# A change to a kernel

A Trainium2 kernel in Tile for eight cores. Each change is traced through the code before it is run; then its result is given, and at the end why.

## The inputs

From the reference program:

~~~python
kernel_name = 'mk_cond_resid_d2_seqx_r2_4241dc'
~~~

The reference program's inputs, by name, type and shape, before any split over the cores:

~~~text
x: bfloat16 [64, 128, 512]
cond_2048: bfloat16 [64, 1024]
L0_cond_W_in: bfloat16 [2048, 512]
L0_cond_W_conv: bfloat16 [1024, 1, 4]
L0_cond_b_conv: bfloat16 [1024]
L0_cond_ln_g: bfloat16 [1024]
L0_cond_ln_b: bfloat16 [1024]
L0_cond_W_xproj: bfloat16 [48, 1024]
L0_cond_W_dt: bfloat16 [16, 16]
L0_cond_b_dt: bfloat16 [16]
L0_cond_A_log: bfloat16 [16]
L0_cond_D: bfloat16 [1024]
L0_cond_W_out: bfloat16 [512, 1024]
L1_cond_q_weight: bfloat16 [512, 512]
L1_cond_k_weight: bfloat16 [512, 512]
L1_cond_v_weight: bfloat16 [512, 512]
L1_cond_w_weight: bfloat16 [512, 512]
L1_cond_u_weight: bfloat16 [512, 512]
~~~

## The kernel

This version passes the check below. Parts that the changes do not touch are left out, as marked.

~~~python
import numpy as np
import ml_dtypes
import concourse.bass as bass
from concourse import mybir, dve_ops
BF = mybir.dt.bfloat16
F32 = mybir.dt.float32
AF = mybir.ActivationFunctionType
ALU = mybir.AluOpType
AX = mybir.AxisListType
NB, T, DM, DI, DS = 8, 128, 512, 1024, 16
NT = 8
NH = 16
ACT_STEPS = [4, 6, 8, 10, 12, 14]
UB_PARTS = [slice(0, 4), slice(5, 10, 2), slice(11, 16, 2)]
def input_shard_spec():
    c = ("core_a", "core_b", "hbm")
    return {"x": (c, None, None), "cond_2048": (c, None)}
def _consts():
    p = np.arange(128)
    cols = {}
    cols["ident"] = np.eye(128)
    cols["mb"] = (p[:, None] % 8 == np.arange(8)[None]).astype(np.float32)
    cols["mt"] = (p[:, None] // 8 == np.arange(16)[None]).astype(np.float32)
    cols["gm"] = (p[:, None] // 16 == np.arange(8)[None]).astype(np.float32)
    cols["od"] = (p[:, None] % 16 == np.arange(16)[None]).astype(np.float32)
    sel = np.zeros((128, 128))
    sel[:8] = (np.arange(8)[:, None] == p[None] % 8)
    cols["sel"] = sel
    tb = np.zeros((128, 2, 128))
    for g in range(4):
        for b in range(8):
            tb[32 * g + b] = (p % 8 == b) & ((g == 0) | (p // 8 == g - 1))
    tb[8] = 1
    tb[32:, 1] = 0
    cols["tb"] = tb.reshape(128, 256)
    oh = np.zeros((128, 128))
    oh[:16] = (np.arange(16)[:, None] == p[None] % 16)
    cols["ohT"] = oh
    e = np.zeros((128, 4, 128))
# ... lines 40 to 49 left out
class _Clock:
    def __init__(self):
        self.free = dict(vector=0.0, scalar=0.0, gpsimd=0.0, tensor=0.0)
        self.cur, self.last = 0.0, None
    def begin(self, at):
        self.cur, self.last = at, None
    def op(self, e, cost):
        start = max(self.free[e], self.cur if e != self.last else 0.0)
        end = start + cost
        self.free[e] = end
        self.cur = max(self.cur, end + (150 if e != "tensor" else 250))
        self.last = e
        return end
class _Eng:
    def __init__(self, eng, name, clk):
        self._e, self._n, self._c = eng, name, clk
    def __getattr__(self, attr):
        f = getattr(self._e, attr)
        if attr.startswith("dma"):
            return f
        def call(*a, **k):
            o = k.get("out", a[0] if a else None)
            n = 1
            for v in o.shape[1:]:
                n *= v
            if self._n == "tensor":
                c = max(27.0, n * 0.513 + 3)
            elif self._n == "scalar":
                c = 60 + 0.833 * n + 95 * (("scale" in k) + ("bias" in k) + ("accum_out" in k))
            elif self._n == "gpsimd":
                c = 505.0 if ALU.pow in a else (170 + 1.5 * n if attr == "tensor_scalar" else 100 + 1.95 * n)
            else:
# ... lines 82 to 85 left out
def kernel(tc, ins, outs):
# ... lines 87 to 90 left out
    W = {k[3:]: v for k, v in ins.items() if k.startswith("L")}
    clk = _Clock()
    V, S, G, PE = [_Eng(getattr(nc, n), n, clk) for n in ("vector", "scalar", "gpsimd", "tensor")]
    es = ExitStack()
    with es:
        cp = es.enter_context(tc.sbuf_pool(name="cp", bufs=1))
        sp = es.enter_context(tc.sbuf_pool(name="sp", bufs=2))
# ... lines 98 to 100 left out
        py = es.enter_context(tc.psum_pool(name="py", bufs=1))
        pw = es.enter_context(tc.psum_pool(name="pw", bufs=2))
        dp = es.enter_context(tc.tile_pool(name="dp", bufs=1, space=bass.MemoryType.DRAM))
        def PW():
            return pw.tile([128, 512], F32, name="w")
        carr, off = _consts()
        ct = cp.tile([128, carr.shape[1]], BF, name="ct")
        C = {k: ct[:, a:b] for k, (a, b) in off.items()}
        ident, mb, mt, gm, od = C["ident"], C["mb"], C["mt"], C["gm"], C["od"]
# ... lines 110 to 112 left out
        def load_x(i):
            xrow[i] = sg3.tile([128, 512], BF, name="xrow", bufs=4)
            nc.sync.dma_start(xrow[i][:], x[:, 16 * i:16 * i + 16, :].rearrange("b t m -> t b m"))
        def trans_x(i):
            st8[i]["xTi"] = sp.tile([128, 4, 128], BF, name="xTi", bufs=3)
            nc.sync.dma_start_transpose(st8[i]["xTi"][:], xrow[i][:])
        winT = cp.tile([128, 4, 2 * DI], BF, name="winT")
        win = W["cond_W_in"]
        wxT = cp.tile([128, 8, 48], BF, name="wxT")
        condt = cp.tile([8, 1024], BF, name="condt")
        wcv = cp.tile([128, 8, 4], BF, name="wcv")
        lng = cp.tile([128, 8], BF, name="lng")
        lnb = cp.tile([128, 8], BF, name="lnb")
        gb2 = cp.tile([2, 1024], BF, name="gb2")
        bcv = cp.tile([128, 8], BF, name="bcv")
        ab = cp.tile([16, 2], BF, name="ab")
        wxd = sg3.tile([16, 1024], BF, name="wxd", tag="xnb")
        wdtT = cp.tile([16, 16], BF, name="wdtT")
        Drep = cp.tile([128, 1024], BF, name="Drep")
        load_x(0)
        def win_t(h):
            nc.sync.dma_start_transpose(winT[:, :, h * 512:(h + 1) * 512], win[h * 512:(h + 1) * 512, :])
# ... lines 135 to 154 left out
        zer = cp.tile([128, 16], F32, name="zer")
        V.memset(zer[:], 0.0)
        onep = cp.tile([128, 1], F32, name="onep")
        V.memset(onep[:], 1.0)
        g0 = sg3.tile([128, 1024], F32, name="g")
        V.memset(g0[:], 0.0)
        nhalf = cp.tile([128, 1], F32, name="nhalf")
        phalf = cp.tile([128, 1], F32, name="phalf")
        V.memset(nhalf[:], -0.5)
        V.memset(phalf[:], 0.5)
        dcv = cp.tile([128, 4, 8, 128], BF, name="dcv")
        dg = cp.tile([128, 8, 128], BF, name="dg")
        idb = ident.unsqueeze(1).to_broadcast([128, 8, 128])
        R = cp.tile([128, 8, 51], BF, name="R")
        Rr = cp.tile([128, 8, 100], BF, name="Rr")
        SR = cp.tile([128, 100], F32, name="SR")
        a01 = cp.tile([128, 1], F32, name="a01")
        bdt = cp.tile([128, 1], F32, name="bdt")
        bc = lambda ap, n: ap.unsqueeze(2).to_broadcast([128, 8, n])
        tb2 = cp.tile([128, 1024], BF, name="tb2")
        tembT = cp.tile([128, 8, 8], BF, name="tembT")
        def setup_bias():
            pt = pw.tile([128, 1024], BF, name="w")
# ... lines 178 to 180 left out
            cs = cp.tile([128, 8, 4], F32, name="cs")
# ... lines 182 to 185 left out
            tbT = s1.tile([128, 8, 4, 32], BF, name="tbT", tag="xw")
# ... lines 187 to 190 left out
            pt = pw.tile([128, 1024], BF, name="w")
# ... lines 192 to 194 left out
        def setup_conv():
            for k in range(4):
                V.tensor_tensor(dcv[:, k, :, :], idb, wcv[:, :, k:k + 1].to_broadcast([128, 8, 128]), ALU.mult)
        def setup_stats():
# ... lines 199 to 201 left out
            wxc = cp.tile([128, 8, 48], BF, name="wxc")
# ... lines 203 to 214 left out
            SRm = cp.tile([128, 51], F32, name="SRm")
# ... lines 216 to 227 left out
        def gen_xT(i):
            d = st8[i]
            if i > 0:
                return
            pt = pw.tile([128, 1024], BF, name="w")
            for k in range(4):
                PE.transpose(pt[:, k * 128:(k + 1) * 128], xrow[i][:, k * 128:(k + 1) * 128], ident)
            xTi = sp.tile([128, 4, 128], BF, name="xTi", bufs=3)
            S.copy(xTi[:], pt[:, 0:512].rearrange("p (k t) -> p k t", k=4))
            d["xTi"] = xTi
        def gen_A1(i):
            d = st8[i]
            E = V if i == 0 else G
            tbs = C["tb"][:, 0:128] if i == 0 else C["tb"][:, 128:256]
            gen_xT(i)
            xr = sp.tile([128, 8, 152], BF, name="xr")
            if i == 0:
                G.memset(xr[:, :, 0:24], 0.0)
            else:
                S.copy(xr[:, :, 0:24], xrp[0][:, :, 128:152])
            xrp[0] = xr
            yield 0, 1, False
            xTi = d["xTi"]
            for hf in range(2):
                p = PW()
                for q in range(4):
                    a = hf * 4 + q
                    o = p[:, q * 128:(q + 1) * 128]
                    for k in range(4):
                        PE.matmul(o, winT[:, k, a * 128:(a + 1) * 128], xTi[:, k, :], start=k == 0, stop=k == 3)
                    if q == 1:
                        yield 460, 0, True
                S.copy(xr[:, hf * 4:hf * 4 + 4, 24:152], p[:].rearrange("p (q t) -> p q t", q=4))
                yield 460, hf, False
            xc = sp.tile([128, 8, 128], BF, name="xc")
            sq = s1.tile([128, 8, 128], BF, name="sq")
            for hf in range(2):
                p = PW()
                for q in range(4):
                    a = hf * 4 + q
                    o = p[:, q * 128:(q + 1) * 128]
                    for k in range(4):
                        s0 = 24 - 8 * (3 - k)
                        PE.matmul(o, dcv[:, k, a, :], xr[:, a, s0:s0 + 128], start=k == 0, stop=False)
                    PE.matmul(o, tb2[:, a * 128:(a + 1) * 128], tbs, start=False, stop=True)
                    if q == 1:
                        yield 460, 0, True
                hs = slice(hf * 4, hf * 4 + 4)
                S.activation(xc[:, hs, :], p[:].rearrange("p (q t) -> p q t", q=4), AF.Silu)
                if i == 0:
                    V.tensor_tensor(sq[:, hs, :], xc[:, hs, :], xc[:, hs, :], ALU.mult)
                else:
                    S.activation(sq[:, hs, :], xc[:, hs, :], AF.Square)
                yield 560, 2 * hf, False
            ps = PW()
            for a in range(8):
                PE.matmul(ps[:, 0:51], xc[:, a, :], R[:, a, :], start=a == 0, stop=a == 7)
            for a in range(8):
                PE.matmul(ps[:, 64:66], sq[:, a, :], Rr[:, a, 48:50], start=a == 0, stop=a == 7)
            s = sp.tile([128, 66], F32, name="s")
            S.copy(s[:, 0:51], ps[:, 0:51])
            S.copy(s[:, 64:66], ps[:, 64:66])
            d.update(xc=xc, s=s)
            yield 450, 1, False
        def gen_gate(i):
            d = st8[i]
            gt = sp.tile([128, 8, 128], BF, name="gt")
# ... lines 295 to 307 left out
        def gen_A2(i):
            d = st8[i]
            E = V if i == 0 else G
            xc, s = d["xc"], d["s"]
            w = sp.tile([128, 64], F32, name="wk")
# ... lines 313 to 320 left out
            bcd = sp.tile([128, 48], F32, name="bcd")
            E.tensor_scalar(bcd[:], s[:, 0:48], rstd, 0.0, ALU.mult, ALU.add)
            E.tensor_tensor(bcd[:], bcd[:], SR[:, 51:99], ALU.add)
            vc = sp.tile([128, 2, 8, 16], BF, name="vc")
# ... lines 325 to 328 left out
            ms = sp.tile([128, 2], BF, name="ms")
# ... lines 330 to 335 left out
            ad = sp.tile([128, 16], F32, name="ad")
            cT = sp.tile([128, 16], F32, name="cT")
# ... lines 338 to 340 left out
            pm = pw.tile([128, 1024], BF, name="w")
            PE.transpose(pm[0:2, 0:128], ms[:], ident)
            msT = sp.tile([2, 128], BF, name="msT")
# ... lines 344 to 353 left out
            P = sp.tile([128, 16], F32, name="P")
            V.tensor_tensor_scan(P[:], ad[:], zer[:], Pprev[0], ALU.mult, ALU.add)
            Pprev[0] = P[:, 15:16]
            iP = sp.tile([128, 16], F32, name="iP")
            V.reciprocal(iP[:], P[:])
            w2 = sp.tile([128, 16, 8], BF, name="w2")
# ... lines 360 to 362 left out
            xn = sp.tile([128, 1024], BF, name="xn")
# ... lines 364 to 372 left out
            vb = sp.tile([128, 8, 16], BF, name="vb")
# ... lines 374 to 379 left out
            bdp = sp.tile([128, 16], F32, name="bdp")
            S.copy(bdp[:], pi[:, 0:16])
            ubt = sp.tile([128, 16], F32, name="ubt")
            S.copy(ubt[:], pi[:, 16:32])
            E.tensor_tensor(bdp[:], bdp[:], bcd[:, 0:16], ALU.mult)
            vu = sp.tile([128, 8, 16], BF, name="vu")
            E.tensor_tensor(vu[:], bdp[:].unsqueeze(1).to_broadcast([128, 8, 16]),
                            mb.unsqueeze(2).to_broadcast([128, 8, 16]), ALU.mult)
            ub = sp.tile([128, 16, 128], BF, name="ub")
            hi = sp.tile([128, 16], F32, name="hi")
            lo = sp.tile([128, 16], F32, name="lo")
            cb = sp.tile([128, 16, 8], BF, name="cb")
            parts = [slice(0, 4), slice(4, 8), slice(8, 12), slice(12, 16)] if i == 0 else UB_PARTS
            for q, ts in enumerate(parts):
# ... lines 394 to 397 left out
                if q == 0:
                    G.tensor_scalar(hi[:], iP[:], 10.0, 0.0, ALU.mult, ALU.add)
                    G.tensor_scalar(lo[:], iP[:], -10.0, 0.0, ALU.mult, ALU.add)
                    G.tensor_tensor(ubt[:], ubt[:], iP[:], ALU.mult)
                    G.tensor_tensor(cT[:], cT[:], P[:], ALU.mult)
                    G.tensor_tensor(cb[:], cT[:].unsqueeze(2).to_broadcast([128, 16, 8]),
                                    gm.unsqueeze(1).to_broadcast([128, 16, 8]), ALU.mult)
            yield 30, 0, False
            xnD = s1.tile([128, 1024], BF, name="xnD")
            dr = sp.tile([128, 128], BF, name="dr")
            S.activation(dr[:], ident, AF.Copy, scale=rstd)
            d.update(ubt=ubt, ub=ub, hi=hi, lo=lo, cb=cb, xn=xn, xnD=xnD, dr=dr)
        gcur = [g0]
        is_a = lambda i, t: i > 0 and t in ACT_STEPS
        us = {}
        xnb = {}
        def load_xnb(i, t):
            xnb[(i, t)] = sg3.tile([128, 1024], BF, name="xnb")
            nc.sync.dma_start(xnb[(i, t)][:], xn_d[i % 2][8 * t:8 * t + 8, :].unsqueeze(1).broadcast_to([8, 16, 1024]))
        def emit_ua(i, t):
            u = sp.tile([128, 1024], F32, name="ua", tag="big")
            S.activation(u[:], xnb.pop((i, t))[:], AF.Copy, scale=st8[i]["ubt"][:, t:t + 1])
            us[(i, t)] = u
        def emit_u(i, t):
            if t >= 16:
                i, t = i + 1, t - 16
            if i >= NT or (i, t) in us or is_a(i, t):
                return
            d = st8[i]
            u = pu.tile([128, 1024], F32, name="u")
            for hf in range(2):
                PE.matmul(u[:, hf * 512:(hf + 1) * 512], d["ub"][:, t, :], d["xn"][:, hf * 512:(hf + 1) * 512],
                          start=True, stop=True)
            us[(i, t)] = u
        def emit_y(i, t, g):
            d = st8[i]
            if t == 0:
                d["y"] = py.tile([128, 8, 128], F32, name="y")
            y = d["y"]
            gv = g[:].bitcast(BF).rearrange("p (j two) -> p j two", two=2)
            for a in range(8):
                PE.matmul(y[:, a, 8 * t:8 * t + 8], gv[:, a * 128:(a + 1) * 128, 1], d["cb"][:, t, :],
                          start=t == 0 and a % 4 == 0, stop=False, skip_group_check=True)
        def emit_D(i):
            d = st8[i]
            for a in range(8):
                PE.matmul(d["y"][:, a, :], d["xnD"][:, a * 128:(a + 1) * 128], d["dr"][:], start=False, stop=True,
                          skip_group_check=True)
        def emit_yg(i):
            d = st8[i]
            yg = s1.tile([128, 8, 128], BF, name="yg")
            V.tensor_tensor(yg[:], d["y"][:], d["gt"][:], ALU.mult)
            d["yg"] = yg
        from itertools import chain
        class Fill:
            def __init__(self):
                self.gens, self.held, self.named = [], None, {}
            def add(self, g, at=99):
                self.gens.insert(at, [g, 0.0, False])
            def extend(self, key, g):
                old = self.named.get(key)
                for e in self.gens:
                    if e[0] is old:
                        e[0] = self.named[key] = chain(old, g)
                        return
                self.named[key] = g
                self.add(g, 1)
            def until(self, key, cond):
                while not cond():
                    self._run(self.held or [e for e in self.gens if e[0] is self.named[key]][0])
            def _run(self, e):
                clk.begin(e[1])
                try:
                    _, delay, hold = next(e[0])
                except StopIteration:
                    if e in self.gens:
                        self.gens.remove(e)
                    self.held = None
                    return
                e[1] = 0.0 if hold else clk.cur + (3000 if delay >= 4 else 0)
                self.held = e if hold else None
                e[2] = hold is None
            def fill(self, until):
                while clk.free["tensor"] < until:
                    e = self.held
                    if e is None:
                        now = max(clk.free["tensor"], clk.free["vector"] - 1500)
                        dn = clk.free["vector"] + 300
                        ready = [g for g in self.gens if g[1] <= (dn if g[2] else now)]
                        if not ready:
                            nxt = min([g[1] for g in self.gens if not g[2]], default=until)
                            if nxt >= until:
                                break
                            clk.free["tensor"] = nxt
                            continue
                        e = ready[0]
                    self._run(e)
            def finish(self, g):
                while any(e[0] is g for e in self.gens):
                    self._run(self.held or [e for e in self.gens if e[0] is g][0])
            def drain(self):
                while self.gens:
                    e = self.held or min(self.gens, key=lambda e: e[1])
                    clk.free["tensor"] = max(clk.free["tensor"], e[1])
                    self._run(e)
        F = Fill()
        FILL = 1050
        woT = cp.tile([128, 8, 512], BF, name="woT")
        lw = {n: cp.tile([128, 4, 512], BF, name=f"l{n}T") for n in "qkvuw"}
        s1rep = cp.tile([128, 512], BF, name="s1rep")
        qkdc = cp.tile([128, 4, 8], F32, name="qkdc")
        vrep = cp.tile([128, 512], BF, name="vrep")
        udw = cp.tile([128, 512], BF, name="udw")
        winv = cp.tile([128, 512], BF, name="winv")
        wdr = cp.tile([128, 8, 512], BF, name="wdr")
        flags = set()
        xn_d = [dp.tile([128, 1024], BF, name=f"xn_d{q}") for q in range(2)]
        wd_d = dp.tile([8, 512], BF, name="wd_d")
        def load_L1():
            nc.sync.dma_start_transpose(woT[:], W["cond_W_out"][:, :])
            for n in "qkvuw":
                nc.sync.dma_start_transpose(lw[n][:], W[f"cond_{n}_weight"][:, :])
        def gen_L1():
            cT2 = cp.tile([128, 8, 8], BF, name="cT2")
            G.tensor_tensor(cT2[:], tembT[:], tembT[:], ALU.mult)
            s2rep = s1.tile([128, 512], BF, name="s2rep", tag="sk")
            for q, dst in ((0, s1rep), (1, s2rep)):
                p = PW()
                PE.matmul(p[:], sel, condt[:, q * 512:(q + 1) * 512], start=True, stop=True)
                S.copy(dst[:], p[:])
                yield 220, 0, False
            rq = cp.tile([128, 5, 32], F32, name="rq")
            for j, n in enumerate("qkvuw"):
                w2 = sp.tile([128, 4, 512], BF, name="wsq", tag="big")
                for h in range(2):
                    S.activation(w2[:, 2 * h:2 * h + 2, :], lw[n][:, 2 * h:2 * h + 2, :], AF.Square)
                    yield 0, 0, False
                a0 = 0 if n in "qkv" else 4
                pq = PW()
                for o in range(4):
                    for k in range(4):
                        PE.matmul(pq[:, o * 8:o * 8 + 8], w2[:, k, o * 128:(o + 1) * 128], cT2[:, a0 + k, :], start=k == 0, stop=k == 3)
                S.copy(rq[:, j, :], pq[:, 0:32])
                yield 400, 0, False
            G.tensor_scalar(rq[:], rq[:], 1e-8, 0.0, ALU.add, ALU.add)
            G.tensor_tensor(rq[:, 0, :], rq[:, 0, :], rq[:, 1, :], ALU.mult)
            S.activation(rq[:], rq[:], AF.Sqrt)
            rr = cp.tile([128, 5, 32], F32, name="rr")
            yield 0, 0, False
            V.reciprocal(rr[:], rq[:])
            yield 0, 0, False
            G.tensor_scalar(qkdc[:].rearrange("p o b -> p (o b)"), rr[:, 0, :], 32.0 ** -0.5, 0.0, ALU.mult, ALU.add)
            G.tensor_tensor(rr[:, 3, :], rr[:, 3, :], rq[:, 4, :], ALU.mult)
            wds = cp.tile([128, 32], BF, name="wds")
            G.tensor_copy(wds[:], rr[:, 4, :])
            p = PW()
            for o in range(4):
                PE.matmul(p[0:8, o * 128:(o + 1) * 128], wds[:, o * 8:o * 8 + 8], ident, start=True, stop=True)
            wdb = sp.tile([8, 512], BF, name="wdb", tag="qt")
            S.copy(wdb[:], p[0:8, :])
            nc.sync.dma_start(wd_d[:], wdb[:])
            nc.sync.dma_start(wdr[:].rearrange("p b o -> p (b o)"),
                              wd_d[:].rearrange("b o -> (b o)").unsqueeze(0).broadcast_to([128, 4096]))
            yield 200, 0, False
            for src, dst in ((rr[:, 2, :], vrep), (rr[:, 3, :], udw), (rq[:, 4, :], winv)):
                rep = sp.tile([128, 4, 16, 8], BF, name="rep", tag="qt")
                G.tensor_copy(rep[:], src.rearrange("p (o b) -> p o b", o=4).unsqueeze(2).to_broadcast([128, 4, 16, 8]))
                yield 0, 0, False
                p = PW()
                for o in range(4):
                    PE.matmul(p[:, o * 128:(o + 1) * 128], rep[:, o, :, :].rearrange("p t b -> p (t b)"), ident, start=True, stop=True)
                S.copy(dst[:], p[:])
                flags.add(["vrep", "udw", "winv"][[id(vrep), id(udw), id(winv)].index(id(dst))])
                if dst is vrep:
                    G.tensor_tensor(vrep[:], vrep[:], s2rep[:], ALU.mult)
                yield 260, 0, False
        qT = cp.tile([128, 4, NB, T], BF, name="qT")
        kT = cp.tile([128, 4, NB, T], BF, name="kT")
        vbm = cp.tile([128, NB, 512], BF, name="vbm")
        bbm = cp.tile([128, NB, 512], BF, name="bbm")
        v_d = dp.tile([T, NB, 512], BF, name="v_d")
        b_d = dp.tile([T, NB, 512], BF, name="b_d")
        def gen_E(i):
            d = st8[i]
            last = i == NT - 1
            E = V if last else G
            p = PW()
            PE.matmul(p[:], ident, xrow[i][:], start=True, stop=False)
            for a in range(8):
                PE.matmul(p[:], d["yg"][:, a, :], woT[:, a, :], start=False, stop=a == 7)
                if a in (2, 5):
                    yield 700, 0, True
            d["wo"] = True
            x1 = sp.tile([128, 512], BF, name="x1")
            S.copy(x1[:], p[:])
            xs = s1.tile([128, 512], F32, name="xs")
            E.tensor_tensor(xs[:], x1[:], s1rep[:], ALU.mult)
            yield 430, 2, False
            w = sp.tile([128, 8], F32, name="wk2")
            jk = s1.tile([128, 512], BF, name="jk")
# ... lines 598 to 600 left out
            E.tensor_scalar(v1, nm, nm, e2, ALU.mult, ALU.subtract)
            E.tensor_scalar(v1, v1, -1.0, 0.0, ALU.mult, ALU.max)
            E.tensor_scalar(v1, v1, 1e-5, 0.0, ALU.add, ALU.add)
            G.tensor_tensor(rs, v1, nhalf[:], ALU.pow)
            E.tensor_tensor(nb, nm, rs, ALU.mult)
            yield 0, 3, False
            xl = s1.tile([128, 512], BF, name="xl")
            S.activation(xl[:], xs[:], AF.Identity, bias=nb, scale=rs)
            xlT = sp.tile([128, 4, 128], BF, name="xlT")
            yield 0, 0, False
            if last:
                pt = pw.tile([128, 1024], BF, name="w")
                for k in range(4):
                    PE.transpose(pt[:, k * 128:(k + 1) * 128], xl[:, k * 128:(k + 1) * 128], ident)
                S.copy(xlT[:], pt[:, 0:512].rearrange("p (k t) -> p k t", k=4))
            else:
                nc.sync.dma_start_transpose(xlT[:], xl[:])
            yield 0, 4, False
            tb = slice(16 * i, 16 * i + 16)
            while "vrep" not in flags:
                yield 0, 4, False
            p = PW()
            for k in range(4):
                PE.matmul(p[:], xlT[:, k, :], lw["v"][:, k, :], start=k == 0, stop=k == 3)
                if k == 1:
                    yield 430, 0, True
            vs = sp.tile([128, 512], BF, name="vs")
            if last:
                V.tensor_tensor(vs[:], p[:], vrep[:], ALU.mult)
            else:
                S.copy(vs[:], p[:])
                G.tensor_tensor(vs[:], vs[:], vrep[:], ALU.mult)
            yield 0, 0, False
            nc.sync.dma_start(v_d[tb, :, :].rearrange("t b o -> (t b) o"), vs[:])
            vT = sp.tile([128, 4, 128], BF, name="vT")
            if last:
                pt = pw.tile([128, 1024], BF, name="w")
                for k in range(4):
                    PE.transpose(pt[:, k * 128:(k + 1) * 128], vs[:, k * 128:(k + 1) * 128], ident)
                S.copy(vT[:], pt[:, 0:512].rearrange("p (k t) -> p k t", k=4))
            else:
                nc.sync.dma_start_transpose(vT[:], vs[:])
            yield 430, 0, False
            for n, dst in (("q", qT), ("k", kT)):
                p = PW()
                for o in range(4):
                    for k in range(4):
                        PE.matmul(p[:, o * 128:(o + 1) * 128], lw[n][:, k, o * 128:(o + 1) * 128], xlT[:, k, :],
                                  start=k == 0, stop=k == 3)
                    if o == 1:
                        yield 450, 0, True
                if n == "q":
                    qt = sp.tile([128, 512], BF, name="qt")
                    S.copy(qt[:], p[:])
                    for o in range(4):
                        G.tensor_tensor(dst[:, o, :, tb].rearrange("p b t -> p t b"),
                                        qt[:, o * 128:(o + 1) * 128].rearrange("p (t b) -> p t b", b=8),
                                        qkdc[:, o, :].unsqueeze(1).to_broadcast([128, 16, 8]), ALU.mult)
                else:
                    for o in range(4):
                        S.copy(dst[:, o, :, tb].rearrange("p b t -> p t b"),
                               p[:, o * 128:(o + 1) * 128].rearrange("p (t b) -> p t b", b=8))
                yield 450, 0, False
            nc.sync.dma_start(vbm[tb, :, :], v_d[tb, :, :])
            d.update(x1=x1, vT=vT)
            if not last:
                F.extend("Eb", gen_Eb(i))
        def gen_Eb(i):
            d = st8[i]
            tb = slice(16 * i, 16 * i + 16)
            E = V if i == NT - 1 else G
            x1, vT = d["x1"], d["vT"]
            while "winv" not in flags:
                yield 0, 4, False
            p = PW()
            for k in range(4):
                PE.matmul(p[:], vT[:, k, :], lw["u"][:, k, :], start=k == 0, stop=k == 3)
                if k == 1:
                    yield 430, 0, True
            sk = s1.tile([128, 512], F32, name="sk")
            S.copy(sk[:], p[:])
            xw = s1.tile([128, 512], F32, name="xw")
            G.tensor_tensor(xw[:], x1[:], winv[:], ALU.mult)
            yield 0, 0, False
            bs = sp.tile([128, 512], BF, name="bs")
            E.tensor_tensor(sk[:], sk[:], udw[:], ALU.mult)
            E.tensor_tensor(bs[:], sk[:], xw[:], ALU.add)
            yield 0, 0, False
            nc.sync.dma_start(b_d[tb, :, :].rearrange("t b o -> (t b) o"), bs[:])
            yield 0, 4, False
            nc.sync.dma_start(bbm[tb, :, :], b_d[tb, :, :])
            yield 430, 0, False
        mpad = [cp.tile([128, 4, 32], BF, name=f"mpad{j}") for j in range(2)]
        at_st = [dict() for _ in range(NB)]
        def attn_S(b):
            mp = mpad[b % 2]
            for r2 in range(2):
                p = pu.tile([128, 2, 4, 128], F32, name="u")
                for o in range(4):
                    for rr in range(2):
                        r = r2 * 2 + rr
                        PE.matmul(p[:, rr, o, :], qT[32 * r:32 * r + 32, o, b, :], kT[32 * r:32 * r + 32, o, b, :],
                                  start=True, stop=True)
                V.tensor_reduce(mp[:, 2 * r2:2 * r2 + 2, 0:4], p[:], AX.X, ALU.max, negate=True)
        def attn_mT(b):
            pt = pw.tile([128, 1024], BF, name="w")
            PE.transpose(pt[:, 0:128], mpad[b % 2][:].rearrange("p r c -> p (r c)"), ident)
            mT = sp.tile([128, 128], BF, name="mT")
            S.copy(mT[:], pt[:, 0:128])
            at_st[b]["mT"] = mT
        def attn_T(b):
            mT = at_st[b]["mT"]
            PT = sp.tile([128, 4, 4, 128], BF, name="PT", tag="big")
            for r2 in range(2):
                p = pu.tile([128, 2, 4, 128], F32, name="u")
                for o in range(4):
                    for z in range(2):
                        for rr in range(2):
                            r = r2 * 2 + rr
                            rs = slice(32 * r, 32 * r + 32)
                            if z == 0:
                                PE.matmul(p[:, rr, o, :], kT[rs, o, b, :], qT[rs, o, b, :], start=True, stop=False)
                            else:
                                PE.matmul(p[:, rr, o, :], C["eh"][rs, o * 128:(o + 1) * 128], mT[rs, :], start=False, stop=True)
                S.activation(PT[:, 2 * r2:2 * r2 + 2, :, :], p[:], AF.Exp)
            at_st[b]["PT"] = PT
        def attn_V(b):
            PT = at_st[b]["PT"]
            pv = py.tile([128, 8, 128], F32, name="y")
            pvv = pv[:].rearrange("p a t -> p (a t)")
            for h in range(NH):
                o, r = h // 4, h % 4
                PE.matmul(pvv[:, h * 32:(h + 1) * 32], PT[:, r, o, :], vbm[:, b, h * 32:(h + 1) * 32], start=True, stop=True)
                PE.matmul(pvv[:, 512 + h:513 + h], PT[:, r, o, :], ones[:, 0:1], start=True, stop=True)
            rc = sp.tile([128, 16], F32, name="rc")
            V.reciprocal(rc[:], pvv[:, 512:528])
            at = sp.tile([128, 16, 32], BF, name="at", tag="vs")
            V.tensor_tensor(at[:], pvv[:, 0:512].rearrange("p (h d) -> p h d", h=16),
                            rc[:].unsqueeze(2).to_broadcast([128, 16, 32]), ALU.mult)
            at_st[b]["at"] = at
        def attn_aT(b):
            pt = pw.tile([128, 1024], BF, name="w")
            atf = at_st[b]["at"][:].rearrange("p h d -> p (h d)")
            for k in range(4):
                PE.transpose(pt[:, k * 128:(k + 1) * 128], atf[:, k * 128:(k + 1) * 128], ident)
            aT = sp.tile([128, 4, 128], BF, name="aT", tag="vT")
            S.copy(aT[:], pt[:, 0:512].rearrange("p (k t) -> p k t", k=4))
            at_st[b]["aT"] = aT
        def attn_W(b):
            aT = at_st[b]["aT"]
            p = PW()
            PE.matmul(p[:], ident, bbm[:, b, :], start=True, stop=False)
            for k in range(4):
                PE.matmul(p[:], aT[:, k, :], lw["w"][:, k, :], start=False, stop=k == 3)
            fin = sp.tile([128, 512], BF, name="fin", tag="bs")
            V.tensor_tensor(fin[:], p[:], wdr[:, b, :], ALU.mult)
            at_st[b]["fin"] = fin
        def run_all(g):
            for _ in g:
                pass
        ENG = mybir.EngineType
        with tc.manual_schedule(engines={ENG.PE, ENG.DVE, ENG.Activation, ENG.Pool, ENG.SP}):
# ... lines 763 to 765 left out
            for _ in range(5):
                next(gA)
            setup_stats()
            run_all(gA)
            run_all(gen_A2(0))
            trans_x(1)
            load_L1()
# ... lines 773 to 775 left out
            emit_u(0, 1)
            gA1 = {1: gen_A1(1)}
            ur, dend = {}, 0.0
            gA2, gg = {}, {0: gen_gate(0)}
            F.add(gg[0])
            F.add(gA1[1])
            for i in range(NT):
                d = st8[i]
                G.tensor_tensor(d["xnD"][:], d["xn"][:], Drep[:], ALU.mult)
                if i + 2 < NT:
                    load_x(i + 2)
                if i > 0 and i + 1 < NT:
                    F.finish(gA1[i + 1])
                    gA2[i + 1] = gen_A2(i + 1)
                    F.add(gA2[i + 1], 0)
                if i > 0:
                    for z in ACT_STEPS[:3]:
                        load_xnb(i, z)
                late, tile0 = None, clk.free["vector"]
                for t in range(16):
                    g = sg3.tile([128, 1024], F32, name="g")
                    clk.begin(ur.get((i, t), 0.0))
                    V.custom_op(dve_ops.TENSOR_ADD_SAT, out=g[:], in0=gcur[0][:], in1=us[(i, t)][:],
                                s0=d["hi"][:, t:t + 1], s1=d["lo"][:, t:t + 1])
                    done = clk.free["vector"]
                    gcur[0] = g
                    if t == 0 and i > 0:
                        if i > 1:
                            F.until("E", lambda: "wo" in st8[i - 2])
                        clk.begin(dend)
                        emit_yg(i - 1)
                        F.extend("E", gen_E(i - 1))
                        gg[i] = gen_gate(i)
                        F.add(gg[i], 2)
                    if t == 3 and i > 0 and i + 2 < NT:
                        gA1[i + 2] = gen_A1(i + 2)
                        F.add(gA1[i + 2])
                    if i == 0 and t == 2:
                        F.add(gen_L1())
                    if i == 0 and t == 7:
                        F.finish(gA1[1])
                        gA2[1] = gen_A2(1)
                        F.add(gA2[1], 0)
                        gA1[2] = gen_A1(2)
                        F.add(gA1[2])
                    if t == 2 and i + 2 < NT:
                        trans_x(i + 2)
                    if t == 14 and i + 1 < NT:
                        F.finish(gA2[i + 1])
                    if is_a(i, t + 3):
                        clk.begin(done - 1256)
                        emit_ua(i, t + 3)
                        ur[(i, t + 3)] = clk.cur
                    if is_a(i, t - 1):
                        nx = [z for z in ACT_STEPS if z > t - 1][2:3]
                        if nx:
                            load_xnb(i, nx[0])
                    clk.begin(done)
                    if t == 15:
                        F.finish(gg[i])
                        clk.begin(done)
                        emit_y(i, t, g)
                        emit_D(i)
                        dend = clk.cur
                        emit_u(i, t + 2)
                        ur[(i + 1, 1)] = clk.cur
                    else:
                        emit_u(i, t + 2)
                        if not is_a(i, t + 2):
                            ur[(i, t + 2) if t < 14 else (i + 1, t - 14)] = clk.cur
                        if t == 0:
                            late = g
                        elif t == 1:
                            emit_y(i, 0, late)
                        if t > 0:
                            emit_y(i, t, g)
                    F.fill(max(max(done, ur.get((i, t + 1), 0.0)) + 1083, clk.free["tensor"] + FILL))
            F.drain()
            emit_yg(NT - 1)
            run_all(gen_E(NT - 1))
            run_all(gen_Eb(NT - 1))
        ev2 = cp.tile([128, 2, 8, 512], BF, name="ev2", tag="winT")
        every = [cp.tile([128, 8, 512], BF, name=f"every{q}", tag=t)[:] for q, t in enumerate(("dcv", "woT"))]
        every += [ev2[:, 0], ev2[:, 1]]
        NQ = len(every)
        groups = [list(range(8))]
        ov = out.rearrange("(r b) t o -> b t r o", b=8)
        from concourse.libnrt import PhysicalAddress, get_dma_mask_from_physical
        from concourse.replica_groups import logical_to_physical_core_id
        for ev in every:
            G.memset(ev, 0.0)
        def gather(cc, j, b):
            ev, sem = every[b % NQ], cc.sems[j]
            for arm in tc.SwitchCoreId([ENG.Pool], n=128):
                rank = arm.logical % 8
                base = arm.logical - rank
                root = PhysicalAddress.from_phys(logical_to_physical_core_id(base))
                masks = [get_dma_mask_from_physical(logical_to_physical_core_id(base + r), root.phys) for r in range(8)]
                cc.remote_dma(ev[:, rank, :], at_st[b]["fin"][:], remote_sem=sem, pid=root.pnc, routing_id=root.rid,
                              dma_engine_mask=masks[rank])
                if rank == 0:
                    cc.wait_inc(sem, sum(m.bit_count() for m in masks), acquire=[ev])
            nc.sync.dma_start(ov[b], ev)
        with tc.manual_schedule(engines={ENG.PE, ENG.DVE, ENG.Activation}):
            attn_iter = iter(range(NB + 3))
            def attn_step():
                b = next(attn_iter)
                if b < NB:
                    attn_S(b)
# ... lines 885 to 896 left out
            for c in range(2):
                with tc.collective(replica_groups=groups, shared_outs=every, sems=NQ, alternate_barrier_sems=True) as cc:
                    for j in range(NQ):
                        attn_step()
                        gather(cc, j, c * NQ + j)
~~~

## The check

Each version is built for the chip and then run in the instruction-level simulator with its race detector on. The run must end, and the outputs must be finite and agree with the reference within bounds. A version can fail by a data race, a semaphore race, a deadlock, NaN or inf, wrong values, a read of memory that it has not written, or a refusal by the build. The simulator fills memory that was never written with NaN and refuses most reads of bytes that still belong to an earlier tile. Tile gives a tile its slot at its first write; tiles of one tag take their slots in the order in which the code first writes them, while other ready work may be reordered; a deadlock over slots is found when the kernel is built.

## Change 1, to the kernel above

~~~diff
--- before.py
+++ after.py
@@ -10,8 +10,8 @@
 NB, T, DM, DI, DS = 8, 128, 512, 1024, 16
 NT = 8
 NH = 16
-ACT_STEPS = [4, 6, 8, 10, 12, 14]
-UB_PARTS = [slice(0, 4), slice(5, 10, 2), slice(11, 16, 2)]
+ACT_STEPS = [3, 5, 7, 9, 11, 13, 15]
+UB_PARTS = [slice(0, 3), slice(4, 9, 2), slice(10, 15, 2)]
 def input_shard_spec():
     c = ("core_a", "core_b", "hbm")
     return {"x": (c, None, None), "cond_2048": (c, None)}
@@ -462,6 +462,15 @@
                         return
                 self.named[key] = g
                 self.add(g, 1)
+            def follow(self, g, h):
+                e = next((e for e in self.gens if e[0] is g), None)
+                if e is None:
+                    self.add(h, 0)
+                else:
+                    self.gens.remove(e)
+                    e[0] = chain(g, h)
+                    self.gens.insert(0, e)
+                self.top = self.gens[0][0]
             def until(self, key, cond):
                 while not cond():
                     self._run(self.held or [e for e in self.gens if e[0] is self.named[key]][0])
@@ -501,7 +510,7 @@
                     clk.free["tensor"] = max(clk.free["tensor"], e[1])
                     self._run(e)
         F = Fill()
-        FILL = 1050
+        HORIZON = 3200
         woT = cp.tile([128, 8, 512], BF, name="woT")
         lw = {n: cp.tile([128, 4, 512], BF, name=f"l{n}T") for n in "qkvuw"}
         s1rep = cp.tile([128, 512], BF, name="s1rep")
@@ -580,6 +589,7 @@
         def gen_E(i):
             d = st8[i]
             last = i == NT - 1
+            late = i >= NT - 3
             E = V if last else G
             p = PW()
             PE.matmul(p[:], ident, xrow[i][:], start=True, stop=False)
@@ -608,61 +618,75 @@
             S.activation(xl[:], xs[:], AF.Identity, bias=nb, scale=rs)
             xlT = sp.tile([128, 4, 128], BF, name="xlT")
             yield 0, 0, False
-            if last:
+            if late:
                 pt = pw.tile([128, 1024], BF, name="w")
                 for k in range(4):
                     PE.transpose(pt[:, k * 128:(k + 1) * 128], xl[:, k * 128:(k + 1) * 128], ident)
                 S.copy(xlT[:], pt[:, 0:512].rearrange("p (k t) -> p k t", k=4))
             else:
                 nc.sync.dma_start_transpose(xlT[:], xl[:])
-            yield 0, 4, False
+            yield 0, 0 if late else 4, False
             tb = slice(16 * i, 16 * i + 16)
-            while "vrep" not in flags:
-                yield 0, 4, False
-            p = PW()
-            for k in range(4):
-                PE.matmul(p[:], xlT[:, k, :], lw["v"][:, k, :], start=k == 0, stop=k == 3)
-                if k == 1:
-                    yield 430, 0, True
-            vs = sp.tile([128, 512], BF, name="vs")
+            def part_v():
+                while "vrep" not in flags:
+                    yield 0, 4, False
+                p = PW()
+                for k in range(4):
+                    PE.matmul(p[:], xlT[:, k, :], lw["v"][:, k, :], start=k == 0, stop=k == 3)
+                    if k == 1:
+                        yield 430, 0, True
+                vs = sp.tile([128, 512], BF, name="vs")
+                if last:
+                    V.tensor_tensor(vs[:], p[:], vrep[:], ALU.mult)
+                else:
+                    S.copy(vs[:], p[:])
+                    G.tensor_tensor(vs[:], vs[:], vrep[:], ALU.mult)
+                yield 0, 0, False
+                nc.sync.dma_start(v_d[tb, :, :].rearrange("t b o -> (t b) o"), vs[:])
+                vT = sp.tile([128, 4, 128], BF, name="vT")
+                if late:
+                    pt = pw.tile([128, 1024], BF, name="w")
+                    for k in range(4):
+                        PE.transpose(pt[:, k * 128:(k + 1) * 128], vs[:, k * 128:(k + 1) * 128], ident)
+                    S.copy(vT[:], pt[:, 0:512].rearrange("p (k t) -> p k t", k=4))
+                else:
+                    nc.sync.dma_start_transpose(vT[:], vs[:])
+                yield 430, 0, False
+                d["vT"] = vT
+            def part_qk():
+                for n, dst in (("q", qT), ("k", kT)):
+                    p = PW()
+                    for o in range(4):
+                        for k in range(4):
+                            PE.matmul(p[:, o * 128:(o + 1) * 128], lw[n][:, k, o * 128:(o + 1) * 128], xlT[:, k, :],
+                                      start=k == 0, stop=k == 3)
+                        if o == 1:
+                            yield 450, 0, True
+                    if n == "q" and late:
+                        for o in range(4):
+                            V.tensor_tensor(dst[:, o, :, tb].rearrange("p b t -> p t b"),
+                                            p[:, o * 128:(o + 1) * 128].rearrange("p (t b) -> p t b", b=8),
+                                            qkdc[:, o, :].unsqueeze(1).to_broadcast([128, 16, 8]), ALU.mult)
+                    elif n == "q":
+                        qt = sp.tile([128, 512], BF, name="qt")
+                        S.copy(qt[:], p[:])
+                        for o in range(4):
+                            G.tensor_tensor(dst[:, o, :, tb].rearrange("p b t -> p t b"),
+                                            qt[:, o * 128:(o + 1) * 128].rearrange("p (t b) -> p t b", b=8),
+                                            qkdc[:, o, :].unsqueeze(1).to_broadcast([128, 16, 8]), ALU.mult)
+                    else:
+                        for o in range(4):
+                            S.copy(dst[:, o, :, tb].rearrange("p b t -> p t b"),
+                                   p[:, o * 128:(o + 1) * 128].rearrange("p (t b) -> p t b", b=8))
+                    yield 450, 0, False
             if last:
-                V.tensor_tensor(vs[:], p[:], vrep[:], ALU.mult)
+                yield from part_qk()
+                yield from part_v()
             else:
-                S.copy(vs[:], p[:])
-                G.tensor_tensor(vs[:], vs[:], vrep[:], ALU.mult)
-            yield 0, 0, False
-            nc.sync.dma_start(v_d[tb, :, :].rearrange("t b o -> (t b) o"), vs[:])
-            vT = sp.tile([128, 4, 128], BF, name="vT")
-            if last:
-                pt = pw.tile([128, 1024], BF, name="w")
-                for k in range(4):
-                    PE.transpose(pt[:, k * 128:(k + 1) * 128], vs[:, k * 128:(k + 1) * 128], ident)
-                S.copy(vT[:], pt[:, 0:512].rearrange("p (k t) -> p k t", k=4))
-            else:
-                nc.sync.dma_start_transpose(vT[:], vs[:])
-            yield 430, 0, False
-            for n, dst in (("q", qT), ("k", kT)):
-                p = PW()
-                for o in range(4):
-                    for k in range(4):
-                        PE.matmul(p[:, o * 128:(o + 1) * 128], lw[n][:, k, o * 128:(o + 1) * 128], xlT[:, k, :],
-                                  start=k == 0, stop=k == 3)
-                    if o == 1:
-                        yield 450, 0, True
-                if n == "q":
-                    qt = sp.tile([128, 512], BF, name="qt")
-                    S.copy(qt[:], p[:])
-                    for o in range(4):
-                        G.tensor_tensor(dst[:, o, :, tb].rearrange("p b t -> p t b"),
-                                        qt[:, o * 128:(o + 1) * 128].rearrange("p (t b) -> p t b", b=8),
-                                        qkdc[:, o, :].unsqueeze(1).to_broadcast([128, 16, 8]), ALU.mult)
-                else:
-                    for o in range(4):
-                        S.copy(dst[:, o, :, tb].rearrange("p b t -> p t b"),
-                               p[:, o * 128:(o + 1) * 128].rearrange("p (t b) -> p t b", b=8))
-                yield 450, 0, False
+                yield from part_v()
+                yield from part_qk()
             nc.sync.dma_start(vbm[tb, :, :], v_d[tb, :, :])
-            d.update(x1=x1, vT=vT)
+            d["x1"] = x1
             if not last:
                 F.extend("Eb", gen_Eb(i))
         def gen_Eb(i):
@@ -728,6 +752,8 @@
             PT = at_st[b]["PT"]
             pv = py.tile([128, 8, 128], F32, name="y")
             pvv = pv[:].rearrange("p a t -> p (a t)")
+            for _ in range(3):
+                PE.matmul(pvv[:, 640:1024], ident, lw["w"][:, 0, 0:384], start=True, stop=True)
             for h in range(NH):
                 o, r = h // 4, h % 4
                 PE.matmul(pvv[:, h * 32:(h + 1) * 32], PT[:, r, o, :], vbm[:, b, h * 32:(h + 1) * 32], start=True, stop=True)
@@ -785,9 +811,7 @@
                 if i + 2 < NT:
                     load_x(i + 2)
                 if i > 0 and i + 1 < NT:
-                    F.finish(gA1[i + 1])
-                    gA2[i + 1] = gen_A2(i + 1)
-                    F.add(gA2[i + 1], 0)
+                    F.follow(gA1[i + 1], gen_A2(i + 1))
                 if i > 0:
                     for z in ACT_STEPS[:3]:
                         load_xnb(i, z)
@@ -813,15 +837,13 @@
                     if i == 0 and t == 2:
                         F.add(gen_L1())
                     if i == 0 and t == 7:
-                        F.finish(gA1[1])
-                        gA2[1] = gen_A2(1)
-                        F.add(gA2[1], 0)
+                        F.follow(gA1[1], gen_A2(1))
                         gA1[2] = gen_A1(2)
                         F.add(gA1[2])
                     if t == 2 and i + 2 < NT:
                         trans_x(i + 2)
                     if t == 14 and i + 1 < NT:
-                        F.finish(gA2[i + 1])
+                        F.finish(F.top)
                     if is_a(i, t + 3):
                         clk.begin(done - 1256)
                         emit_ua(i, t + 3)
@@ -849,7 +871,7 @@
                             emit_y(i, 0, late)
                         if t > 0:
                             emit_y(i, t, g)
-                    F.fill(max(max(done, ur.get((i, t + 1), 0.0)) + 1083, clk.free["tensor"] + FILL))
+                    F.fill(done + HORIZON)
             F.drain()
             emit_yg(NT - 1)
             run_all(gen_E(NT - 1))
@@ -862,8 +884,6 @@
         ov = out.rearrange("(r b) t o -> b t r o", b=8)
         from concourse.libnrt import PhysicalAddress, get_dma_mask_from_physical
         from concourse.replica_groups import logical_to_physical_core_id
-        for ev in every:
-            G.memset(ev, 0.0)
         def gather(cc, j, b):
             ev, sem = every[b % NQ], cc.sems[j]
             for arm in tc.SwitchCoreId([ENG.Pool], n=128):
~~~

### Trace

1. Hunks in order.
- `ACT_STEPS` becomes seven odd steps. `UB_PARTS` becomes {0,1,2}, {4,6,8}, {10,12,14}. These touch `ub`, tags `xnb` and `big`, and the `u` PSUM tiles.
- `Fill.follow` and `F.top` replace `F.finish(gA1[..])`, `gA2` and `F.add(.., 0)`. They touch emission order only.
- `FILL` becomes `HORIZON = 3200`, and the last line of the step loop becomes `F.fill(done + HORIZON)`.
- `gen_E` gains `late` for i = 5, 6, 7: PE transposes for `xlT` and `vT`, and VectorE for q. It is split into `part_v` and `part_qk`, and the last tile runs qk first.
- `attn_V` gains three matmuls into `pvv[:, 640:1024]`.
- The loop `for ev in every: G.memset(ev, 0.0)` is removed. It touches tags `dcv`, `woT` and `winT`.

2. Does every step of a tile with i > 0 still have a u? Steps off the list are 0,1,2,4,6,8,10,12,14, which are exactly the nine in the new `UB_PARTS`. For step 3, `is_a(i, t + 3)` holds at t=0 and calls `emit_ua(i, 3)`. `ACT_STEPS[:3]` has loaded 3, 5 and 7 at the tile start. At t=4, `[5,7,9,11,13,15][2:3]` loads 9; t=6 loads 11, t=8 loads 13 and t=10 loads 15. At t=12 the list is [13,15] and nothing loads, while `emit_ua(i, 15)` pops the 15 loaded at t=10. All seven pops find their key. Tile 0 keeps its four parts and all sixteen PE steps.

3. Tag `big` within one tile: u(3) is emitted at t=0, u(5) at t=2 and u(7) at t=4. With two slots u(7) takes the slot of u(3), whose only reader was issued at t=3. That order holds through u(15) at t=12, which reuses the slot of u(11), read at t=11. `wsq` in `gen_L1` shares the tag, and a `wsq` still open across two `emit_ua` calls could form a cycle. Its window is two yields, and the generator is added at t=2 of tile 0, ahead of `gA1[2]`. The exact clock depends on omitted cost lines, so only a small risk remains.

4. Does `follow` keep A1 before A2? `e[0] = chain(g, h)` starts the body of `gen_A2` only after A1 is exhausted, so `d["xc"]` and `d["s"]` exist. The entry object is unchanged, so a `held` reference stays valid. `extend` renames only named generators, and `top` is the unnamed chain; `finish(F.top)` at t=14 matches it by identity. With A1 already done, `add(h, 0)` leaves h at index 0 and top = h. For i=6, `gA1[7]` was created at i=5, t=3.

5. Could A1(i+2) overtake A1(i+1), now that the latter need not be finished? A1(i+2) reads `xrp[0][:, :, 128:152]`, and `sq` comes from `s1`, whose buffer count is left out. In tile 0, A1(1) is queued before t=0 and A1(2) at t=7. At about 69 ns per 128-column matmul, the input projection of A1(1) is about 2.2 us, and eight fills reaching 3200 ns beyond `done` cover that. In later tiles A1(i+1) is queued from t=3 of the preceding tile, moved to index 0 at the tile start, and has the fills of t=0, 1 and 2 before A1(i+2) appears behind it. Its yields carry delays below 4, so no 3000 ns penalty lets the later one pass. Overtaking looks improbable, though the clock cannot be totalled from the printed lines.

6. `gen_E` late path. VectorE takes one PSUM input `p` and one SBUF input `qkdc`, and writes `qT` in SBUF. The Trainium skill allows at most one tensor input from PSUM, so this is legal. `qkdc` is written in `gen_L1` before `vrep` is flagged; `part_v` waits on that flag before `part_qk` for i=5 and 6, and tile 7 runs after `F.drain()`. `vT` is stored by `part_v` and `x1` before `F.extend("Eb", ...)`, so `gen_Eb` finds both. In tile 7, `v_d` is written in `part_v`, before the `vbm` load, and `xlT` is filled before either part.

7. The added matmuls in `attn_V`: 384 fp32 columns are 1536 bytes, from byte 2560 to 4096, inside the second bank of the `y` tile. Their `start=True` clears bits of that bank. The Trainium skill's PSUM page says `first_mm` clears bits over the bank, not data; the later one-column sums at 512..527 each start and finish in one matmul, so nothing pending is lost. Columns 640..1023 are never read.

8. The removed memset. `every` holds four views: tag `dcv` (8 KiB), tag `woT` (8 KiB) and the two halves of `ev2` on tag `winT` (16 KiB). The earlier tiles filled those bytes with conv diagonals and weights. Who writes `ev` now? Only `cc.remote_dma(ev[:, rank, :], ..., pid=root.pnc, routing_id=root.rid, ...)`. `root` comes from `base = arm.logical - rank`, so all eight ranks send into rank 0's SBUF. On rank 0, `cc.wait_inc(sem, ..., acquire=[ev])` covers all eight slices before the store.

9. What do ranks 1 to 7 read? After the arms, `nc.sync.dma_start(ov[b], ev)` stands outside any test of the rank, so every core reads all 8 x 512 columns of its own `ev`. On rank 3, for instance, no remote write is addressed to that core, `wait_inc` is skipped, and no local instruction writes `ev`. In the version before, the memset supplied zeros under the name of the new tile. Now the bytes still hold `dcv`, `woT` or `winT`.

10. Could another line close it? `shared_outs=every` names the buffers to the collective, which may order the peers' writes after the old readers and may claim the slots; its body is not printed. Even a claim does not put data in the bytes of ranks 1 to 7. Rank 0 itself appears covered by the eight writes and the acquire. If the simulator treated the declaration as a write, or did not examine the other ranks, the run would go through; the printed lines do not establish that.

11. Weighing. The schedule changes carry small possible risks in steps 3 and 5. The `ev` read on ranks 1 to 7 occurs on every schedule at the first `gather`, b=0, through the tile on tag `dcv`. The forecast is that the simulator refuses that store's read as bytes of an earlier tile or unwritten memory. The main doubt is whether the collective's declaration counts as a write.

Verdict before the run: it reads memory that it has not written, or goes out of bounds (chance of passing: 42 in 100).

### Result

The version read memory that it had not written, or went out of bounds.

~~~text
concourse.bass_interp.WorkerFailure: Worker process crashed during simulation: 2 (exit code 1), 3 (exit code 1), 4 (exit code 1), 5 (exit code 1), 7 (exit code 1), 8 (exit code 1)
Worker 2 raised RuntimeError: Attempt to read data for sbuf tensor every0_4942 (id: 621) accessed memory that's potentially conflicting with
- dcv_162 (line 165, id: 26)
(The other workers' errors are in this exception's `raised`, and on stderr.)
~~~

## Trying a fix

Steps 8 and 9 found this fault: on a core other than rank 0, `nc.sync.dma_start(ov[b], ev)` reads `every0`, which no instruction there has written, so its bytes still belong to `dcv`, as the message of worker 2 says. The removed `G.memset(ev, 0.0)` was the only write of all four views there.

~~~diff
--- before.py
+++ after.py
@@ -885,4 +885,6 @@
         from concourse.libnrt import PhysicalAddress, get_dma_mask_from_physical
         from concourse.replica_groups import logical_to_physical_core_id
+        for ev in every:
+            G.memset(ev, 0.0)
         def gather(cc, j, b):
             ev, sem = every[b % NQ], cc.sems[j]
~~~

The memset gives each of the four buffers a local write under its new name on every core, as in the version that passed, so the store on ranks 1 to 7 reads zeros. No space is added. What remains are risks the first failure may have hidden: slot order on tag `big`, a possible overtaking of one A1 generator by the next, and the new matmuls in `attn_V`. The simulation reached the gather, so the build accepted the slots, and these weigh little. Chance of passing: 88 in 100.

The patched version passed the check.

The run confirms that the restored loop cures the fault: each core now writes all four views before its stores, so cores other than rank 0 store zeros. The patched version was not run on a chip. It gives up one part of the change, the removed memset, and keeps the rest. Whether rank 0 needs the memset was not tested alone, and no schedule hunk is proven by itself.

## Why change 1 failed

The check itself states the rule that decides the case: most reads of bytes that still belong to an earlier tile are refused. Before the change, the memset made `every` the owner of those bytes on all eight cores and put zeros there, so the store outside the rank test had something to read.

On a chip the seven other cores would store stale convolution and projection weights into their `out`. Whether anyone uses the other cores' `out` is not printed, so harm there is undecided; not run.

The trace in hindsight. Steps 8 and 9 decided it. The result settles the doubt of step 10: `shared_outs=every` did not make the bytes count as written, and the simulator did examine other cores. Step 5 has two slips that do not touch the verdict. The block `if i == 0 and t == 7:` stands before that step's `F.fill`, so seven fills, not eight, come before `gA1[2]` is added. For tile 1, that generator was queued at t=7 of tile 0, not at t=3. Steps 3 and 5 rested on left-out cost lines; the failing version was built and reached the gather's store, so no build-time slot deadlock arose from tag `big`, and the patched version keeps the same schedule changes and passes.

To carry over. When a memset of a receive buffer is removed, check on every core, not only the root, what writes the buffer before anything there reads it, such as a store that stands outside the rank test, above all when the buffer reuses another tile's tag.
